# A change to a kernel

A Trainium2 kernel in raw Bass. Each change is traced through the code before it is run; then its result is given, and at the end why.

## The kernel

This version passes the check below. Parts that the changes do not touch are left out, as marked.

~~~python
import math
from contextlib import ExitStack
import concourse.bass as bass
from concourse import mybir
F32 = mybir.dt.float32
F16 = mybir.dt.float16
F32R = mybir.dt.float32r
I32 = mybir.dt.int32
ALU = mybir.AluOpType
ACT = mybir.ActivationFunctionType
AX = mybir.AxisListType
P = 128
EPS = 1e-5
def wait(eng, sem, value):
    if not (isinstance(value, int) and value <= 0):
        eng.wait_ge(sem, value)
def build_layer(nc, x, src, dst, W_l, b_l, W_r, wq, bq, wk, bk, wv, bv, wo, bo,
                Wr, br, W1, b1, W2, b2, gamma, beta, out):
    N, D = x.shape
    E = src.shape[0]
    NE, _, F = W1.shape
    C = D // P
    HD = D // 8
    FC = F // P
    NF = 2 * FC
    QT = 4
    QR = QT * P
    NQ = N // QR
    TAIL = N - NQ * QR
    TAILS = [min(P, TAIL - P * s) for s in range(math.ceil(TAIL / P))]
    BN = 2 * P
    NB = math.ceil(N / BN)
    ET = math.ceil(E / P)
    TB = 34
    LAST = ET - (NB - 1) * TB
    NCH = math.ceil(ET / P)
    TCOLS = NB * TB
    BATCH = [(0, 4), (4, 8), (8, 12), (12, 17), (17, 21), (21, 25), (25, 29), (29, 34)]
    NBT = len(BATCH)
    SLOTS = TB // 2
    PARTS = 2
    XS = 2048.0
    RING = 12992
    WIN = P
    LO = [15 * (k // 2) + 7 * (k % 2) - 60 for k in range(TB)]
    CAP = float(math.ceil(N * 1.25 / NE))
    GW = D + 4
    GT = math.ceil(N / P)
    assert TAIL > 0 and len(TAILS) == 2 and NQ % 2 == 0 and NB % 2 == 1 and BN * (NB - 1) == NQ * QR
    xn_table = nc.dram_tensor("xn_table", (N, PARTS * D), F16).ap()
    y_rows = nc.dram_tensor("y_rows", (N, D), F32).ap()
    x1_rows = nc.dram_tensor("x1_rows", (N, D), F32).ap()
    sum_rows = nc.dram_tensor("sum_rows", ((GT + 1) * P, GW), F32).ap()
    with ExitStack() as ctx:
        def sb(name, shape, dtype=F32):
            return ctx.enter_context(nc.sbuf_tensor(name, shape, dtype))
        def sem(name):
            return ctx.enter_context(nc.semaphore(name))
        YT = NB * C * BN - (BN - TAIL)
        yT = sb("yT", [P, YT])
        with nc.sbuf_tensor("mats", [P, 6 * C * D], F32) as mats, nc.sbuf_tensor("edges", [P, 2 * TCOLS], F32) as edges, \
                nc.sbuf_tensor("ring", [P, RING], F32) as ring:
            pass
        W1_lo_t = sb("W1_lo_t", [P, 2 * C * F], F32R)
        sb("rest_of_mats", [P, 6 * C * D - 2 * C * F])
        W2_lo_t = sb("W2_lo_t", [P, NF * D], F32R)
        sb("rest_of_edges", [P, 2 * TCOLS - NF * D])
        HS = 4
        PART_WORDS = 2 * C * F + NF * D + 4 * C * QR + 2 * HS * QR
        parts = sb("parts", [P, PART_WORDS], F32R)
        sb("rest_of_ring", [P, RING - PART_WORDS])
        ohh = sb("ohh", [P, SLOTS * WIN], F16)
        work = sb("work", [P, 9 * 512])
        bl_b, bo_b, gamma_b, beta_b = sb("bl_b", [P, D]), sb("bo_b", [P, D]), sb("gamma_b", [P, D]), sb("beta_b", [P, D])
        M_s, KS_s = sb("M_s", [P, C, D]), sb("KS_s", [P, C, P])
        Wr_s = sb("Wr_s", [P, C, NE])
        bq_c, bq1_c = sb("bq_c", [P, C]), sb("bq1_c", [P, C])
        br_r = sb("br_r", [1, NE])
# ... lines 79 to 84 stand in the diff
        cntp = sb("cntp", [P, 1])
        idxb = sb("idxb", [P, TB], I32)
        mv, bst = sb("mv", [P, QT, 2]), sb("bst", [P, QT, 6])
        rstd2, nmr2 = sb("rstd2", [P, QT]), sb("nmr2", [P, QT])
        rc = sb("rc", [P, BN])
        idx = edges[:, 0:TCOLS].bitcast(I32)
        rel = edges[:, TCOLS:2 * TCOLS]
        def mat(n):
            return mats[:, n * C * D:(n + 1) * C * D].rearrange("p (c d) -> p c d", c=C)
        wk_s, wq_s, wv_s, wo_s, wlT, wrT = (mat(n) for n in range(6))
        msgs = ring[:, 0:TB * PARTS * D // 2].bitcast(F16).rearrange("p (k s d) -> p k s d", s=PARTS, d=D)
        oh = ohh[:, :].rearrange("p (k w) -> p k w", w=WIN)
        at = {"yT": 8 * C * BN, "ring": 0}
        def early(n, whole="yT"):
            at[whole] += n
            return (yT if whole == "yT" else ring)[:, at[whole] - n:at[whole]]
        KXW = D + 1
        xin = [early(QT * D).rearrange("p (s d) -> p s d", d=D) for _ in range(2)]
        xnb = [early(QT * KXW).rearrange("p (s d) -> p s d", d=KXW) for _ in range(2)]
        xTb = [early(C * QR).rearrange("p (c t) -> p c t", c=C) for _ in range(2)]
        xp = [early(QT * PARTS * D // 2, "ring").bitcast(F16).rearrange("p (s d) -> p s d", d=PARTS * D) for _ in range(2)]
        xs = early(QT * D, "ring").rearrange("p (s d) -> p s d", d=D)
        kb1 = [early(2 * D) for _ in range(2)]
        ek = [early(2 * D) for _ in range(2)]
        phi = early(QT * D).rearrange("p (s d) -> p s d", d=D)
        kx_s = early(C * KXW).rearrange("p (c d) -> p c d", c=C)
        kxT = early(C * D).rearrange("p (c d) -> p c d", c=C)
        ks_r = early(D)[0:1, :]
        kvT = early(C * P).rearrange("p (c d) -> p c d", c=C)
        inside = [early(TCOLS) for _ in range(2)]
        raw = inside[0][:, 0:NCH * P].bitcast(I32).rearrange("p (c e) -> p c e", e=P)
        rawf = inside[1][:, 0:NCH * P].rearrange("p (c e) -> p c e", e=P)
        offs = early(TCOLS, "ring").bitcast(I32)
        b1k_b = early(D)
        bv_r = early(D)[0:1, :]
        mask = early(P)
        warm = early(1)
        iota_i = early(WIN).bitcast(I32)
        zeros = early(GW, "ring")
        wraw = [early(C * D).rearrange("p (c d) -> p c d", c=C) for _ in range(2)]
        g_parts = early(PARTS * D // 2, "ring").bitcast(F16)
        g_row = early(GW, "ring")
        g_src = early(1, "ring").bitcast(I32)
        g_dst = early(1, "ring")
        g_dsts = early(P, "ring")
        g_same = early(P, "ring")
        g_before = early(P, "ring")
        g_later = early(P, "ring")
        g_dup, g_pad, g_dup2, g_gap, g_dump = (early(1, "ring") for _ in range(5))
        g_dump_i, g_to = early(1, "ring").bitcast(I32), early(1, "ring").bitcast(I32)
        g_sum = early(GW, "ring")
        g_back = early(GW, "ring")
        g_cnt = early(1, "ring")
        g_mean = early(D, "ring")
        g_out = early(PARTS * D // 2, "ring").bitcast(F16)
        g_node_i, g_node = early(NB, "ring").bitcast(I32), early(NB, "ring")
        g_p, g_ra, g_rb, g_rc = (early(1, "ring") for _ in range(4))
        assert at["yT"] <= YT and at["ring"] <= RING
        xr, xn2, xT2, pq, qb, aggS, r0, x1, yr = (work[:, n * 512:(n + 1) * 512] for n in range(9))
        late_at = [0, PART_WORDS]
        def late(n, dtype=F32):
            k = 0 if dtype == F32R else 1
            late_at[k] += n
            return (parts, ring)[k][:, late_at[k] - n:late_at[k]]
        def w1(v):
            return v.rearrange("p (e c f) -> p e c f", e=2, c=C)
        def w2(v):
            return v.rearrange("p (f d) -> p f d", d=D)
        W1_s, W2_s = w1(mats[:, 0:2 * C * F]), w2(edges[:, 0:NF * D])
        W1_lo, W2_lo = w1(W1_lo_t[:, :]), w2(W2_lo_t[:, :])
        W1_hi, W2_hi = w1(late(2 * C * F, F32R)), w2(late(NF * D, F32R))
        y_hi, y_lo = ([late(C * QR, F32R).rearrange("p (c t) -> p c t", c=C) for _ in range(2)] for _ in range(2))
        h_hi, h_lo = ([late(QR, F32R) for _ in range(HS)] for _ in range(2))
        h_full = [late(QR), M_s[:, :, :].rearrange("p c d -> p (c d)")]
        rt = late(16 * NE)[0:1, :].rearrange("a (r n) -> a r n", n=NE)
        ysr, mean_c, gate_b = (late(C) for _ in range(3))
        gates, pick = late(2)[0:1, :], late(2)[0:1, :].bitcast(I32)
        b1_c = late(2 * FC).rearrange("p (e f) -> p e f", e=2)
        assert late_at[0] == PART_WORDS and late_at[1] <= RING
        z = [t.rearrange("p (s d) -> p s d", d=D)
             for t in (mats[:, 2 * C * F:2 * C * F + QT * D], edges[:, NF * D:NF * D + QT * D])]
        b2_b = ohh[:, 0:4 * D].bitcast(F32).rearrange("p (e d) -> p e d", e=2)
        b2a = ohh[:, 4 * D:6 * D].bitcast(F32)
        b2m = ohh[:, 6 * D:8 * D].bitcast(F32)
        y_in = [work[:, u * QT * D:(u + 1) * QT * D].rearrange("p (s d) -> p s d", d=D) for u in range(2)]
        x1_in = [work[:, (2 + u) * QT * D:(3 + u) * QT * D].rearrange("p (s d) -> p s d", d=D) for u in range(2)]
        pa = ctx.enter_context(nc.psum_tensor("pa", [P, 2, 512], F32))
        pc = ctx.enter_context(nc.psum_tensor("pc", [P, 2, 512], F32))
        pd = ctx.enter_context(nc.psum_tensor("pd", [P, 4, 512], F32))
        names = """waits_taken iota_set iota_float mask_step wk_loaded consts_set ident_set raw_padded raw_loaded raw_float raw_turned raw_taken
            flag_a flag_b flag_sum flag_added flag_set w_loaded biases_loaded wlr_turned wlr_taken bias1_set
            x_loaded0 x_loaded1 p1_bn p1_mv p1_rstd p1_stats xs_made hi_made lo_made xn_ready xn_stored0 xn_stored1 xt_turned xt_made
            k_made kb_made ek_made phi_made kx_done kx_taken kxT_made kxT_taken kv_made kv_taken m_made m_taken
            idx_ready gathered0 gathered1 gathered2 gathered3 gathered4 gathered5
            gathered6 gathered7 oh_ready batch_used agg_done agg_taken
            xr_loaded xn2_ready xt2_turned xt2_ready q_made eq_made phq_made nrm_made nrm_eps nrm_rec qhat_made
            cnt_max cnt_rec r0_made r0b_made o_made g1_made x1a_made x1_made d_bn d_mv d_rstd d_stats
            y_made yt_turned yt_ready x1_stored y_stored
            route_step route_exp logits_made ysum_made mean_made picked gates_made gates_spread gates_taken
            w1_loaded0 w1_loaded1 w2_loaded0 w2_loaded1 b2_loaded w1_hi_made w1_split w2_hi_made w2_split yh_made yl_made hh_made hl_made
            l2_done b2_step b2_made yin_loaded0 yin_loaded1 yb_made xb_made
            h_made h_act o5_made z_made f_bn f_mv f_rstd f_stats zn_made f_scaled fin_made out_stored0 out_stored1
            g_iota g_zeroed g_src_set g_loaded g_row_made g_split g_to_made g_taken g_added g_back_loaded g_mean_made g_mean_stored
            g_replaced g_done g_dsts_made g_turned g_same_made g_summed g_consts g_tests g_dup_made g_dup2_made
            g_cnt_made g_rec_made g_index""".split()
        s = {n: sem(n) for n in names}
        def quad_rows(table, q):
            return table[bass.ds(q * QR, QR), :].rearrange("(s p) d -> p s d", p=P)
        def quad_io(eng, table, tile, q, signal, store):
            if isinstance(q, int) and q == NQ:
                pairs = [(tile[0:n, t, :], table[q * QR + t * P:q * QR + t * P + n, :]) for t, n in enumerate(TAILS)]
            else:
                pairs = [(tile[:, :, :], quad_rows(table, q))]
            for a, b in pairs:
                (eng.dma_start(b, a) if store else eng.dma_start(a, b)).then_inc(signal, 16)
        def quad_dmas(q, u):
            if isinstance(q, int) and q == NQ:
                return 16 * (NQ // 2 + len(TAILS))
            return (q - u) * 8 + 16
        def block_io(eng, table, tile, d, signal, store):
            t3 = tile.rearrange("p (s d) -> p s d", d=D)
            if isinstance(d, int) and d == NB - 1:
                pairs = [(t3[0:n, t, :], table[d * BN + t * P:d * BN + t * P + n, :]) for t, n in enumerate(TAILS)]
            else:
                pairs = [(t3, table[bass.ds(d * BN, BN), :].rearrange("(s p) d -> p s d", p=P))]
            for a, b in pairs:
                (eng.dma_start(b, a) if store else eng.dma_start(a, b)).then_inc(signal, 16)
        def block_dmas(d):
            return 16 * (d + len(TAILS)) if isinstance(d, int) and d == NB - 1 else 16 * (d + 1)
        def over_quads(eng, body, peeled=2, after=None):
            def single(q):
                body(q, q % 2)
                if after:
                    after(q)
            for q in range(peeled):
                single(q)
            with eng.Fori(peeled // 2, NQ // 2 - 1) as i:
                body(2 * i, 0)
                body(2 * i + 1, 1)
            for q in range(NQ - 2, NQ + 1):
                single(q)
        LISTS = 6
        def over_blocks(eng, body):
            for b in range(3):
                body(b, b % 2)
            with eng.Fori(1, (NB - 3) // 2) as i:
                body(2 * i + 1, 1)
                body(2 * i + 2, 0)
            for b in range(NB - 2, NB + 1):
                body(b, b % 2)
        def batch_tiles(b, q):
            k0, k1 = BATCH[q]
            return range(k0, min(k1, LAST) if isinstance(b, int) and b == NB - 1 else k1)
        def batch_gathers(b, q):
            k0, k1 = BATCH[q]
            if isinstance(b, int) and b == NB - 1:
                return 16 * ((k1 - k0) * b + len(batch_tiles(b, q)))
            return 16 * (k1 - k0) * (b + 1)
        def is_int(v, n):
            return isinstance(v, int) and v == n
        def whole(q):
            return [(slice(t, t + 1), n) for t, n in enumerate(TAILS)] if is_int(q, NQ) else [(slice(0, QT), P)]
        minus1 = sb("minus1", [P, 1])
        nv, nh, ny = sb("nv", [P, QT]), sb("nh", [P, QT]), sb("ny", [P, QT])
        NEWTON = 3
        RSQRT_STEPS = 3 + 3 * NEWTON
        (R_LG, R_E1, R_RW, R_E2, R_W, R_T, R_W2, R_IO, R_MX1, R_S1, R_MX2, R_S2, R_M, R_I, R_G, R_U) = range(16)
        ROUTE_EXP = (3, 7, 21)
        W_LOADS, B_LOADS = 16 * 6, 16 * 7
        NG = math.ceil(NCH / 4)
        def hbank(f):
            return (pa if f % 4 < 2 else pc)[:, f % 2, :]
        def y_quad(part, q):
            at = q * 2 * C * BN
            if is_int(q, NQ):
                return [(part[:, c, 0:TAIL], yT[:, at + c * BN:at + c * BN + TAIL]) for c in range(C)]
            return [(part.rearrange("p c (b t) -> p b c t", b=2),
                     yT[:, bass.ds(at, 2 * C * BN)].rearrange("p (b c t) -> p b c t", b=2, c=C))]
        def l2_chunks(q, f):
            return (NF - 1) * q + f + 1 if f >= 0 else (NF - 1) * (q - 1) + NF + f + 1
        def bc(v, n):
            return v.unsqueeze(1).to_broadcast([P, n, v.shape[1]])
# ... lines 267 to 276 left out
        assert LO[TILE_B] == P - 1 and LO[TILE_C] > P - 1 and TILE_C < min(LAST, TB)
        SPLITS = 2 * PARTS - 1
        general_sp = None
        def general_pool(pool):
            pool.iota(g_dump_i, pattern=[[0, 1]], base=GT * P, channel_multiplier=1).then_inc(s["g_iota"], 1)
            pool.iota(g_node_i, pattern=[[BN, NB]], base=0, channel_multiplier=1).then_inc(s["g_iota"], 1)
            pool.affine_select(out=g_later, in_=ones[:, :], compare_op=ALU.is_gt, fill=0.0, base=0,
                               pattern=[[-1, P]], channel_multiplier=1).then_inc(s["g_iota"], 1)
            with pool.Fori(0, GT + 1) as t:
                pool.dma_start(sum_rows[bass.ds(t * P, P), :], zeros[:, :]).then_inc(s["g_zeroed"], 16)
            pool.wait_ge(s["g_zeroed"], 16 * (GT + 1))
            with pool.Fori(0, ET) as t:
                pool.wait_ge(s["g_src_set"], t + 1)
                pool.sem_inc(s["waits_taken"], 1)
                pool.indirect_dma_start(out=g_parts, out_offset=None, in_=xn_table[:, :],
                                        in_offset=bass.IndirectOffsetOnAxis(ap=g_src, axis=0))\
# ... lines 293 to 296 left out
                pool.indirect_dma_start(out=sum_rows[:, :], out_offset=bass.IndirectOffsetOnAxis(ap=g_to, axis=0),
                                        in_=g_sum, in_offset=None, compute_op=ALU.add).then_inc(s["g_added"], 16)
                pool.wait_ge(s["g_added"], 16 * t + 16)
            with pool.Fori(0, GT - 1) as t:
                pool.dma_start(g_back, sum_rows[bass.ds(t * P, P), :]).then_inc(s["g_back_loaded"], 16)
                pool.wait_ge(s["g_split"], SPLITS * (t + 1))
                pool.dma_start(xn_table[bass.ds(t * P, P), :], g_out).then_inc(s["g_mean_stored"], 16)
# ... lines 304 to 318 left out
        def general_dve(dve):
# ... lines 320 to 326 left out
            with dve.Fori(0, ET) as t:
                V.tensor_tensor(g_dst, rel[:, bass.ds(t, 1)], offs[:, bass.ds(t, 1)], ALU.add)
                V.tensor_copy(g_src, idx[:, bass.ds(t, 1)]).then_inc(s["g_src_set"], 1)
                dve.wait_ge(s["g_src_set"], t + 1)
                V.tensor_copy(g_dsts, g_dst.to_broadcast([P, P])).then_inc(s["g_dsts_made"], 1)
                dve.wait_ge(s["g_turned"], t + 1)
                V.tensor_scalar(g_same, pa[:, 0, 0:P], g_dst, None, ALU.is_equal).then_inc(s["g_same_made"], 1)
# ... lines 334 to 366 left out
            idx3, rel3 = (v.rearrange("p (b k) -> p b k", k=TB) for v in (idx, rel))
            V.memset(idx, 0)
            V.memset(rel, -1.0)
# ... lines 370 to 376 left out
            V.tensor_scalar(g_rc, g_p, P - 1.0, BN - LO[TILE_C], ALU.is_equal, ALU.mult)
# ... lines 378 to 384 left out
            for tile, v in ((TILE_A, g_p), (TILE_B, g_rb), (TILE_C, g_rc)):
                V.tensor_copy(rel3[:, :, tile], v.to_broadcast([P, NB]))
            V.tensor_copy(idxb[:, :], idx[:, 0:TB]).then_inc(s["g_replaced"], 1)
# ... lines 388 to 390 left out
        def _(sp):
# ... lines 392 to 440 left out
            for n, e in enumerate(chosen):
                sp.dma_start(W1_s[:, n, :, :], W1[bass.ds(e, 1), :, :].rearrange("a (c p) f -> p (a c) f", p=P))\
                    .then_inc(s[f"w1_loaded{n}"], 16)
                sp.dma_start(b1_c[:, n, :], b1[bass.ds(e, 1), :].rearrange("a (c p) -> p (a c)", p=P),
                             allow_slow_non_contiguous=True)\
                    .then_inc(s[f"w1_loaded{n}"], 16)
                sp.dma_start(W2_s[:, n * FC:(n + 1) * FC, :],
                             W2[bass.ds(e, 1), :, :].rearrange("a (c p) d -> p (a c) d", p=P))\
                    .then_inc(s[f"w2_loaded{n}"], 16)
            for n, e in enumerate(chosen):
                sp.dma_start(b2_b[:, n, :], b2[bass.ds(e, 1), :].rearrange("a d -> (a d)").partition_broadcast(P))\
# ... lines 452 to 469 left out
        def _(pool):
            pool.iota(iota_i, pattern=[[1, WIN]], base=0, channel_multiplier=0).then_inc(s["iota_set"], 1)
# ... lines 472 to 477 left out
            pool.iota(offs[:, :], pattern=[[BN, NB], [15, TB // 2], [7, 2]], base=LO[0], channel_multiplier=0)\
# ... lines 479 to 495 left out
            def stage3(b, u):
                if is_int(b, NB):
                    return
                for q in range(NBT):
# ... lines 500 to 504 left out
                    for k in batch_tiles(b, q):
                        pool.indirect_dma_start(
                            out=msgs[:, k, :, :].rearrange("p s d -> p (s d)"), out_offset=None, in_=xn_table[:, :],
                            in_offset=bass.IndirectOffsetOnAxis(ap=idxb[:, k:k + 1], axis=0))\
                            .then_inc(s[f"gathered{q}"], 16)
            over_blocks(pool, stage3)
            def stage5(q, u):
# ... lines 512 to 516 left out
                pool.tensor_tensor(y_in[u][:, 0:n, :], y_in[u][:, 0:n, :],
                                   b2m[:, :].unsqueeze(1).to_broadcast([P, n, D]), ALU.add).then_inc(s["yb_made"], 1)
                pool.tensor_tensor(x1_in[u][:, 0:n, :], x1_in[u][:, 0:n, :],
                                   beta_b[:, :].unsqueeze(1).to_broadcast([P, n, D]), ALU.add)\
# ... lines 521 to 523 left out
            def finish(q, u):
                n = len(TAILS) if is_int(q, NQ) else QT
                pool.wait_ge(s["zn_made"], q + 1)
                pool.tensor_tensor(z[u][:, 0:n, :], z[u][:, 0:n, :],
                                   gamma_b[:, :].unsqueeze(1).to_broadcast([P, n, D]), ALU.mult)\
# ... lines 529 to 536 left out
        def _(act):
# ... lines 538 to 541 left out
            def normalise(q, u):
# ... lines 543 to 547 left out
                for t, n in tiles:
                    col = q * QT + t
                    ins = nc.scalar.activation(xnb[u][0:n, t, 0:D], xin[u][0:n, t, :], ACT.Identity,
                                               bias=nmr_a[0:n, bass.ds(col, 1)], scale=rstd_a[0:n, bass.ds(col, 1)])
# ... lines 552 to 573 left out
            def indices(b, q):
                ks = batch_tiles(b, q)
                if not ks:
# ... lines 577 to 579 left out
                nc.scalar.activation(idxb[:, ks[0]:ks[-1] + 1], idx[:, bass.ds(b * TB + ks[0], len(ks))], ACT.Copy)\
# ... lines 581 to 599 left out
            def block_xn(b):
                act.wait_ge(s["xr_loaded"], block_dmas(b))
                wait(act, s["r0_made"], b)
                for t, n in block_tiles(b):
                    col = b * 2 + t
                    ins = nc.scalar.activation(xn2[0:n, t * D:(t + 1) * D], xr[0:n, t * D:(t + 1) * D], ACT.Identity,
                                               bias=nmr_a[0:n, bass.ds(col, 1)], scale=rstd_a[0:n, bass.ds(col, 1)])
                ins.then_inc(s["xn2_ready"], 1)
            def block_xnT(b):
                act.wait_ge(s["xt2_turned"], b + 1)
                w = TAIL if is_int(b, NB - 1) else BN
                nc.scalar.activation(pair(xT2)[:, :, 0:w], pair(pd[:, 0, :])[:, :, 0:w], ACT.Copy)\
                    .then_inc(s["xt2_ready"], 1)
            def block_queries(b):
# ... lines 614 to 616 left out
                for c in range(C):
                    nc.scalar.activation(pq[:, c * BN:(c + 1) * BN], pd[:, 1, c * BN:(c + 1) * BN], ACT.Exp,
                                         bias=bq_c[:, c:c + 1])
                for c in range(C):
                    ins = nc.scalar.activation(qb[:, c * BN:(c + 1) * BN], pd[:, 1, c * BN:(c + 1) * BN],
# ... lines 622 to 631 left out
            def block_yT(d):
                act.wait_ge(s["yt_turned"], d + 1)
                w = TAIL if is_int(d, NB - 1) else BN
                for c in range(C):
                    ins = nc.scalar.activation(yT[:, bass.ds(d * C * BN + c * BN, w)], pd[:, 1, c * BN:c * BN + w],
                                               ACT.Copy, accum_out=ysum[:, c, bass.ds(d, 1)])
# ... lines 638 to 700 left out
        def _(pe):
            mm = nc.tensor.matmul
            def add_keys(q, u):
                tiles = list(enumerate(TAILS)) if is_int(q, NQ) else [(t, P) for t in range(QT)]
                for t, n in tiles:
                    if t % 2 == 0:
                        pe.wait_ge(s["phi_made"], 2 * q + t // 2 + 1)
                    for c in range(C):
                        ins = mm(pc[:, c, 0:KXW], phi[0:n, t, c * P:(c + 1) * P], xnb[u][0:n, t, :],
# ... lines 710 to 779 left out
            def turn_xn(d):
                pe.wait_ge(s["xn2_ready"], d + 1)
                wait(pe, s["nrm_eps"], d)
                for h in range(2):
                    n = TAILS[h] if is_int(d, NB - 1) else P
                    for c in range(C):
                        ins = nc.tensor.transpose(pd[:, 0, c * BN + h * P:c * BN + h * P + n],
                                                  xn2[0:n, h * D + c * P:h * D + (c + 1) * P], ident[0:n, 0:n])
                ins.then_inc(s["xt2_turned"], 1)
            def queries(d):
                pe.wait_ge(s["xt2_ready"], d + 1)
                wait(pe, s["yt_ready"], d - 1)
                for o in range(C):
                    for c in range(C):
                        ins = mm(pd[:, 1, o * BN:(o + 1) * BN], wq_s[:, c, o * P:(o + 1) * P],
                                 xT2[:, c * BN:(c + 1) * BN], start=c == 0, stop=c == C - 1)
                ins.then_inc(s["q_made"], 1)
            def normalizers(d):
                pe.wait_ge(s["phq_made"], d + 1)
                for c in range(C):
                    ins = mm(pd[:, 0, c * BN:(c + 1) * BN], KS_s[:, c, :], pq[:, c * BN:(c + 1) * BN],
                             start=True, stop=True)
                ins.then_inc(s["nrm_made"], 1)
            def products(d):
                wait(pe, s["x1_made"], d)
                for a, w, at in ((xT2, wrT, 0), (pq, M_s, D), (aggS, wlT, 0)):
# ... lines 806 to 809 left out
                    for h in range(2):
                        for c in range(C):
                            ins = mm(pd[:, 2 + h, at:at + D], a[:, c * BN + h * P:c * BN + (h + 1) * P], w[:, c, :],
# ... lines 813 to 815 left out
            def turn_y(d):
# ... lines 817 to 819 left out
                for h in range(2):
                    n = TAILS[h] if is_int(d, NB - 1) else P
                    for c in range(C):
                        ins = nc.tensor.transpose(pd[:, 1, c * BN + h * P:c * BN + h * P + n],
# ... lines 824 to 826 left out
            def stage3(b, u):
# ... lines 828 to 832 left out
                for q in range(NBT):
                    ks = batch_tiles(b, q)
                    for k in ks:
# ... lines 836 to 838 left out
                        if k == ks[0]:
                            pe.wait_ge(s["oh_ready"], NBT * b + q + 1)
                            pe.wait_ge(s[f"gathered{q}"], batch_gathers(b, q))
                        slot = k % SLOTS
                        parts = []
                        for db in (-1, 0, 1):
                            c0, c1 = max(LO[k], db * BN), min(LO[k] + WIN, (db + 1) * BN)
                            if c0 < c1 and not (db < 0 and is_int(b, 0)) and not (db > 0 and last_block):
                                parts.append((db, c0 - db * BN, c1 - db * BN, c0 - LO[k]))
                        for db, c0, c1, o0 in parts:
                            v = (u + db) % 2
                            first = (db == 1 and LO[k - 1] + WIN <= BN) or (is_int(b, 0) and k == 0)
# ... lines 851 to 854 left out
                            for c in range(C):
                                for part in range(PARTS):
                                    mm(pa[:, v, c * BN + c0:c * BN + c1], msgs[:, k, part, c * P:(c + 1) * P],
                                       oh[:, slot, o0:o1], start=first and c == 0 and part == 0, stop=closing,
                                       skip_group_check=True)
                            ins = mm(pc[:, v, c0:c1], ones_h[:, :], oh[:, slot, o0:o1], start=first, stop=closing,
# ... lines 861 to 863 left out
                    if ks and not (last_block and ks[-1] == LAST - 1):
# ... lines 865 to 915 left out
        def _(dve):
# ... lines 917 to 922 left out
            V.memset(rel[:, NCH * P:TCOLS], -1.0)
# ... lines 924 to 957 left out
                for n in range(NEWTON):
                    then(V.tensor_tensor(h, yi, yi, ALU.mult))
                    then(V.scalar_tensor_tensor(out=h, in0=h, scalar=-0.5, in1=v, op0=ALU.mult, op1=ALU.mult))
                    then(V.scalar_tensor_tensor(out=ys if n == NEWTON - 1 else yi, in0=h, scalar=1.5, in1=yi,
                                                op0=ALU.add, op1=ALU.mult))
                V.scalar_tensor_tensor(out=nm, in0=mv[:, 0:k, 0], scalar=-1.0, in1=rs, op0=ALU.mult, op1=ALU.mult)\
                    .then_inc(s[done], 1)
            def add_bias(q, pr):
                if pr == 0:
                    wait(dve, s["phi_made"], 2 * q)
                dve.wait_ge(s["k_made"], 2 * q + pr + 1)
                V.tensor_tensor(pair(kb1[pr]), pair(pd[:, 2 + pr, :]), bc(b1k_b[:, :], 2), ALU.add)\
                    .then_inc(s["kb_made"], 1)
            def feature(q, pr):
                dve.wait_ge(s["ek_made"], 2 * q + pr + 1)
                V.scalar_tensor_tensor(out=phi[:, 2 * pr:2 * pr + 2, :], in0=pair(ek[pr]), scalar=1.0,
                                       in1=pair(kb1[pr]), op0=ALU.min, op1=ALU.max).then_inc(s["phi_made"], 1)
            def quad_stats(q, u, fill=()):
                tiles = list(enumerate(TAILS)) if is_int(q, NQ) else [(t, P) for t in range(QT)]
                dve.wait_ge(s[f"x_loaded{u}"], quad_dmas(q, u))
                row_stats([(xin[u][0:n, t, :], n) for t, n in tiles], "p1_bn", "p1_mv", "p1_rstd", "p1_stats", q + 1,
                          rstd_a[:, bass.ds(q * QT, len(tiles))], nmr_a[:, bass.ds(q * QT, len(tiles))], fill)
            def stage1(q, u):
                def second_pair():
                    feature(q, 0)
                    add_bias(q, 1)
                if is_int(q, 0):
                    dve.wait_ge(s["bias1_set"], 1)
                if not (isinstance(q, int) and q + 2 > NQ):
                    quad_stats(q + 2, u, [(RSQRT_STEPS - 3, lambda: add_bias(q, 0)), (RSQRT_STEPS, second_pair)])
                    feature(q, 1)
                elif q < NQ:
                    add_bias(q, 0)
                    second_pair()
                    feature(q, 1)
                else:
                    add_bias(q, 0)
                    feature(q, 0)
            def float_list(n):
                dve.wait_ge(s["raw_loaded"], 48 * (n + 1))
                V.tensor_copy(rawf, raw).then_inc(s["raw_float"], 1)
                if n == 0:
                    dve.wait_ge(s["raw_float"], 1)
                    V.memset(raw[:, NCH - 1, :], 0).then_inc(s["raw_padded"], 1)
            def take_list(n, groups):
                if n == 0:
                    dve.wait_ge(s["iota_set"], 2)
                for g in groups:
                    w = min(4, NCH - 4 * g) * P
                    cols = slice(4 * g * P, 4 * g * P + w)
                    dve.wait_ge(s["raw_turned"], NG * n + g + 1)
                    if n == 0:
                        ins = V.tensor_tensor(rel[:, cols], pa[:, g % 2, 0:w], offs[:, cols], ALU.subtract)
                    else:
                        ins = V.tensor_copy(idx[:, cols], pa[:, g % 2, 0:w])
                    ins.then_inc(s["raw_taken"], 1)
            def lists(q):
                if q == 0:
                    float_list(0)
                if 1 <= q <= 4:
                    take_list((q - 1) // 2, range(NG // 2) if q % 2 else range(NG // 2, NG))
                if q == 2:
                    float_list(1)
                if q == 5:
                    dve.wait_ge(s["wlr_turned"], 1)
                    V.tensor_copy(wlT[:, :, :], pair(pa[:, 0, :]))
                    V.tensor_copy(wrT[:, :, :], pair(pa[:, 1, :])).then_inc(s["wlr_taken"], 1)
                    V.tensor_scalar(bq1_c[:, :], bq_c[:, :], 1.0, None, ALU.add)
                    dve.wait_ge(s["raw_taken"], 2 * NG)
                    dve.wait_ge(s["raw_float"], 2)
                    V.tensor_scalar(inside[0], rel, 0.0, None, ALU.is_ge).then_inc(s["flag_a"], 1)
                if q == NQ - 2:
                    dve.wait_ge(s["flag_a"], 1)
                    V.scalar_tensor_tensor(out=inside[1], in0=rel, scalar=WIN - 1.0, in1=inside[0], op0=ALU.is_le,
                                           op1=ALU.mult).then_inc(s["flag_b"], 1)
                    dve.wait_ge(s["flag_b"], 1)
                    V.tensor_reduce(cntp[:, :], inside[1], AX.X, ALU.add).then_inc(s["flag_sum"], 1)
                if q == NQ - 1:
                    dve.wait_ge(s["flag_added"], 1)
                    V.tensor_scalar(flag[:, :], pa[0:1, 0, 0:1], float(E), None, ALU.is_lt).then_inc(s["flag_set"], 1)
            quad_stats(0, 0)
            quad_stats(1, 1)
            dve.wait_ge(s["iota_set"], 1)
            V.tensor_copy(iota_f[:, :], iota_i).then_inc(s["iota_float"], 1)
            dve.wait_ge(s["wk_loaded"], 32)
            V.tensor_scalar(b1k_b[:, :], b1k_b[:, :], 1.0, None, ALU.add).then_inc(s["bias1_set"], 1)
            over_quads(dve, stage1, LISTS, lists)
            dve.wait_ge(s["kx_done"], NQ + 1)
            V.tensor_copy(kx_s, pc[:, :, 0:KXW]).then_inc(s["kx_taken"], 1)
            dve.wait_ge(s["kx_taken"], 1)
            for c in range(C):
                V.tensor_scalar(KS_s[:, c, :], mask, kx_s[:, c, D:D + 1], None, ALU.mult)
            dve.wait_ge(s["kxT_made"], 1)
            V.tensor_copy(kxT, pair(pd[:, 0, :]))
            V.tensor_copy(ks_r, pd[0:1, 1, 0:D]).then_inc(s["kxT_taken"], 1)
            dve.wait_ge(s["kv_made"], 1)
            V.tensor_tensor(kvT, pair(pd[:, 2, 0:C * P]), bc(mask, 2), ALU.mult).then_inc(s["kv_taken"], 1)
            dve.wait_ge(s["m_made"], 1)
            V.tensor_copy(M_s[:, :, :], pair(pd[:, 3, :])).then_inc(s["m_taken"], 1)
            if_general(dve, general_dve)
# ... lines 1058 to 1072 stand in the diff
                wait(dve, s["x1_made"], d)
                wait(dve, s["agg_taken"], d)
                V.tensor_scalar(rc[:, :], pc[:, u, 0:BN], 1.0, XS, ALU.max, ALU.mult).then_inc(s["cnt_max"], 1)
                dve.wait_ge(s["cnt_max"], d + 1)
                V.reciprocal(rc[:, :], rc[:, :]).then_inc(s["cnt_rec"], 1)
                dve.wait_ge(s["cnt_rec"], d + 1)
                V.tensor_tensor(pair(aggS), pair(pa[:, u, :]), bc(rc[:, :], 2), ALU.mult)\
                    .then_inc(s["agg_taken"], 1)
            def middle(d):
                dve.wait_ge(s["o_made"], d + 1)
                V.tensor_tensor(pair(aggS), pd[:, 2:4, 0:D], bc(bl_b[:, :], 2), ALU.add).then_inc(s["g1_made"], 1)
                dve.wait_ge(s["g1_made"], d + 1)
                dve.wait_ge(s["r0b_made"], d + 1)
                V.scalar_tensor_tensor(out=aggS, in0=aggS, scalar=0.0, in1=r0, op0=ALU.max, op1=ALU.add)\
                    .then_inc(s["x1a_made"], 1)
                dve.wait_ge(s["x1a_made"], d + 1)
                wait(dve, s["x1_stored"], 16 * d)
                wait(dve, s["y_made"], d)
                V.tensor_tensor(pair(x1), pair(aggS), pd[:, 2:4, D:2 * D], ALU.add).then_inc(s["x1_made"], 1)
            def middle_stats(d):
                dve.wait_ge(s["x1_made"], d + 1)
                rows = TAILS if is_int(d, NB - 1) else [P, P]
                row_stats([(x1[0:n, t * D:(t + 1) * D], n) for t, n in enumerate(rows)],
                          "d_bn", "d_mv", "d_rstd", "d_stats", d + 1, rstd2[:, 0:2], nmr2[:, 0:2])
            def residual(b):
                dve.wait_ge(s["xn2_ready"], b + 1)
                wait(dve, s["x1a_made"], b)
                V.tensor_tensor(r0, xr, xn2, ALU.add).then_inc(s["r0_made"], 1)
                dve.wait_ge(s["r0_made"], b + 1)
                V.tensor_tensor(pair(r0), pair(r0), bc(bo_b[:, :], 2), ALU.add).then_inc(s["r0b_made"], 1)
            def query_features(b):
                dve.wait_ge(s["eq_made"], b + 1)
                V.scalar_tensor_tensor(out=pq, in0=pq, scalar=1.0, in1=qb, op0=ALU.min, op1=ALU.max)\
                    .then_inc(s["phq_made"], 1)
            def normalise_queries(b):
                dve.wait_ge(s["nrm_made"], b + 1)
                V.tensor_scalar(qb, pd[:, 0, :], 1e-6, None, ALU.add).then_inc(s["nrm_eps"], 1)
                dve.wait_ge(s["nrm_eps"], b + 1)
                V.reciprocal(qb, qb).then_inc(s["nrm_rec"], 1)
                dve.wait_ge(s["nrm_rec"], b + 1)
                V.tensor_tensor(pq, pq, qb, ALU.mult).then_inc(s["qhat_made"], 1)
            def stage3(b, u):
                d = b - 1
                if is_int(b, NB):
                    neighbours(d, 1 - u)
                    middle(d)
                    middle_stats(d)
                    return
                for q in range(NBT // 2):
                    one_hots(b, q)
                if not is_int(b, 0):
                    neighbours(d, 1 - u)
                one_hots(b, 4)
                one_hots(b, 5)
                if not is_int(b, 0):
                    middle(d)
                residual(b)
                if not is_int(b, 0):
                    middle_stats(d)
                one_hots(b, 6)
                query_features(b)
                one_hots(b, 7)
                normalise_queries(b)
            over_blocks(dve, stage3)
            dve.wait_ge(s["yt_ready"], NB)
            V.tensor_reduce(ysr[:, :], ysum[:, :, :], AX.X, ALU.add).then_inc(s["ysum_made"], 1)
            dve.wait_ge(s["ysum_made"], 1)
            V.tensor_scalar(mean_c[:, :], ysr[:, :], 1.0 / N, None, ALU.mult).then_inc(s["mean_made"], 1)
            V.tensor_copy(rt[:, R_IO, :], iota_f[0:1, 0:NE])
            steps = [0]
            def step(ins):
                steps[0] += 1
                ins.then_inc(s["route_step"], 1)
                dve.wait_ge(s["route_step"], steps[0])
            def row(n, w=NE, at=0):
                return rt[:, n, at:at + w]
            dve.wait_ge(s["logits_made"], 1)
            step(V.tensor_tensor(row(R_LG), pd[0:1, 0, 0:NE], br_r[:, :], ALU.add))
            step(V.tensor_reduce(row(R_MX1, 1), row(R_LG), AX.X, ALU.max))
            step(V.tensor_scalar(row(R_MX1, 1), row(R_MX1, 1), -1.0, None, ALU.mult))
            assert steps[0] == ROUTE_EXP[0]
            dve.wait_ge(s["route_exp"], 1)
            step(V.reciprocal(row(R_S1, 1), row(R_S1, 1)))
            step(V.tensor_scalar(row(R_RW), row(R_E1), row(R_S1, 1), CAP / N, ALU.mult, ALU.min))
            step(V.tensor_reduce(row(R_MX2, 1), row(R_RW), AX.X, ALU.max))
            step(V.tensor_scalar(row(R_MX2, 1), row(R_MX2, 1), -1.0, None, ALU.mult))
            assert steps[0] == ROUTE_EXP[1]
            dve.wait_ge(s["route_exp"], 2)
            step(V.reciprocal(row(R_S2, 1), row(R_S2, 1)))
            step(V.tensor_scalar(row(R_W), row(R_E2), row(R_S2, 1), None, ALU.mult))
            step(V.tensor_reduce(row(R_M, 1), row(R_W), AX.X, ALU.max))
            def first_at(values, largest, n):
                step(V.tensor_scalar(row(R_T), values, largest, float(NE), ALU.is_lt, ALU.mult))
                step(V.tensor_tensor(row(R_U), row(R_T), row(R_IO), ALU.add))
                step(V.tensor_reduce(row(R_I, 1, n), row(R_U), AX.X, ALU.min))
            first_at(row(R_W), row(R_M, 1), 0)
            step(V.tensor_scalar(row(R_T), row(R_IO), row(R_I, 1), -2.0, ALU.is_equal, ALU.mult))
            step(V.tensor_tensor(row(R_W2), row(R_W), row(R_T), ALU.add))
            step(V.tensor_reduce(row(R_M, 1, 1), row(R_W2), AX.X, ALU.max))
            first_at(row(R_W2), row(R_M, 1, 1), 1)
            step(V.tensor_tensor(row(R_M, 1, 2), row(R_M, 1, 1), row(R_M, 1, 0), ALU.subtract))
            V.tensor_copy(pick[:, :], row(R_I, 2)).then_inc(s["picked"], 1)
            step(V.tensor_scalar(row(R_G, 1, 2), row(R_M, 1, 2), 1.0, None, ALU.mult))
            assert steps[0] == ROUTE_EXP[2]
            dve.wait_ge(s["route_exp"], 3)
            step(V.tensor_scalar(row(R_G, 1), row(R_G, 1, 1), 1.0, None, ALU.add))
            step(V.reciprocal(gates[:, 0:1], row(R_G, 1)))
            V.tensor_tensor(gates[:, 1:2], gates[:, 0:1], row(R_G, 1, 1), ALU.mult).then_inc(s["gates_made"], 1)
            dve.wait_ge(s["gates_spread"], 1)
            V.tensor_copy(gate_b[:, :], pd[:, 1, 0:2]).then_inc(s["gates_taken"], 1)
            dve.wait_ge(s["gates_taken"], 1)
            def split_y(q, u):
                dve.wait_ge(s["yh_made"], q + 1)
                for (out, v), (hi, _) in zip(y_quad(y_lo[u], q), y_quad(y_hi[u], q)):
                    ins = V.tensor_tensor(out, v, hi, ALU.subtract)
                ins.then_inc(s["yl_made"], 1)
            split_y(0, 0)
            def split_w1(e):
                dve.wait_ge(s["w1_hi_made"], e + 1)
                V.tensor_tensor(W1_lo[:, e, :, :], W1_s[:, e, :, :], W1_hi[:, e, :, :], ALU.subtract)\
                    .then_inc(s["w1_split"], 1)
            def split_w2(e):
                dve.wait_ge(s[f"w2_loaded{e}"], 16)
                fs = slice(e * FC, (e + 1) * FC)
                V.tensor_scalar(W2_hi[:, fs, :], W2_s[:, fs, :], gate_b[:, e:e + 1], None, ALU.mult)\
                    .then_inc(s["w2_hi_made"], 1)
                dve.wait_ge(s["w2_hi_made"], e + 1)
                V.scalar_tensor_tensor(out=W2_lo[:, fs, :], in0=W2_s[:, fs, :], scalar=gate_b[:, e:e + 1],
                                       in1=W2_hi[:, fs, :], op0=ALU.mult, op1=ALU.subtract).then_inc(s["w2_split"], 1)
            def mix_b2():
                dve.wait_ge(s["b2_loaded"], 32)
                V.tensor_scalar(b2a, b2_b[:, 0, :], gate_b[:, 0:1], None, ALU.mult).then_inc(s["b2_step"], 1)
                dve.wait_ge(s["b2_step"], 1)
                V.scalar_tensor_tensor(out=b2m, in0=b2_b[:, 1, :], scalar=gate_b[:, 1:2], in1=b2a, op0=ALU.mult,
                                       op1=ALU.add).then_inc(s["b2_made"], 1)
            split_w1(0)
            split_w2(0)
            def hidden(q, f):
                w = TAIL if is_int(q, NQ) else QR
                dve.wait_ge(s["hh_made"], NF * q + f + 1)
                V.tensor_tensor(h_lo[f % HS][:, 0:w], h_full[f % 2][:, 0:w], h_hi[f % HS][:, 0:w], ALU.subtract)\
                    .then_inc(s["hl_made"], 1)
            def tiles_of(q):
                return list(enumerate(TAILS)) if is_int(q, NQ) else [(t, P) for t in range(QT)]
            def add_y(q, u):
# ... lines 1218 to 1261 left out
~~~

## The check

Each version is built for the chip and then run in the instruction-level simulator with its race detector on. The run must end, and the outputs must be finite and agree with the reference within bounds. A version can fail by a data race, a semaphore race, a deadlock, NaN or inf, wrong values, a read of memory that it has not written, or a refusal by the build. The simulator fills memory that was never written with NaN and refuses most reads of bytes that still belong to an earlier tile.

## Change 1, to the kernel above

~~~diff
--- before.py
+++ after.py
@@ -79,6 +79,7 @@
         ident, ones = sb("ident", [P, P]), sb("ones", [P, P])
         ones_h = sb("ones_h", [P, P], F16)
         iota_f = sb("iota_f", [P, WIN])
+        iota_h = ring[:, RING - WIN // 2:RING].bitcast(F16)
         rstd_a, nmr_a = sb("rstd_a", [P, (NQ + 1) * QT]), sb("nmr_a", [P, (NQ + 1) * QT])
         ysum = sb("ysum", [P, C, NB])
         flag = sb("flag", [1, 1], I32)
@@ -1058,15 +1059,17 @@
             dve.wait_ge(s["iota_float"], 1)
             dve.wait_ge(s["raw_taken"], 2 * NG)
             dve.wait_ge(s["p1_stats"], NQ + 1)
+            V.tensor_copy(iota_h, iota_f[:, :]).then_inc(s["iota_float"], 1)
+            dve.wait_ge(s["iota_float"], 2)
             def one_hots(b, q):
                 ks = batch_tiles(b, q)
                 if not ks:
                     return
                 wait(dve, s["batch_used"], NBT * b + q - NBT // 2 + 1)
-                m, slot = len(ks), ks[0] % SLOTS
-                where = rel[:, bass.ds(b * TB + ks[0], m)].unsqueeze(2).to_broadcast([P, m, WIN])
-                V.tensor_tensor(oh[:, slot:slot + m, :], bc(iota_f[:, :], m), where, ALU.is_equal)\
-                    .then_inc(s["oh_ready"], 1)
+                for k in ks:
+                    ins = V.tensor_scalar(oh[:, k % SLOTS, :], iota_h[:, :], rel[:, bass.ds(b * TB + k, 1)], None,
+                                          ALU.is_equal)
+                ins.then_inc(s["oh_ready"], 1)
             def neighbours(d, u):
                 dve.wait_ge(s["agg_done"], d + 1)
                 wait(dve, s["o_made"], d)
~~~

### Trace

1. Hunks. Hunk 1 adds the name `iota_h = ring[:, RING - WIN // 2:RING].bitcast(F16)`: words 12928 to 12992 of `ring`, 128 fp16 values, no new space. Hunk 2 adds a DVE copy `iota_f` to `iota_h` with a second increment of `iota_float`, and a wait for 2. It then replaces one broadcast `tensor_tensor` per batch by one `tensor_scalar` per tile, touching `oh`, `rel`, `iota_h` and `oh_ready`.

2. Does anything share words 12928 to 12992 while `iota_h` lives? `work` slots are 512 wide and `xT2` holds C blocks of BN = 256, so C = 2 and D = 256. `msgs` ends at TB * PARTS * D // 2 = 34 * 256 = 8704. It is clear of the tail.

3. The early views on `ring`: `xp` 2 * 1024, `xs` 1024, `offs` 34 NB, then the `zeros` and `g_*` views. The fixed part sums to about 5406, plus 36 NB. Reaching 12928 needs NB near 209. `yT` alone would then take about 107000 words per partition, while the Trainium skill's SBUF page gives about 208 KiB usable, or 53248 words. So the early views end well below the tail.

4. The late views do reach it. PART_WORDS = 4F + 4F + 4096 + 4096. F is not printed; F = 512 gives 12288 and leaves 704 words. `h_full[0]` takes 512, `rt` 16 NE; with NE = 8, `rt` ends at 12928. Then `ysr` 12928, `mean_c` 12930, `gate_b` 12932, `gates` 12934, `pick` 12936, `b1_c` 12938 to 12946. These overlap `iota_h`; is the reuse ordered?

5. The last read of `iota_h` is the last non-empty `one_hots` of block NB-1, whose final instruction increments `oh_ready`. PE does `pe.wait_ge(s["oh_ready"], NBT * b + q + 1)`, then aggregates; DVE goes on from `agg_done` through `middle` and the statistics, and the last `yT` copy follows. DVE waits `dve.wait_ge(s["yt_ready"], NB)` before it writes `ysr`. `rt`, `pick` and `gates` are first written later on DVE, and the `b1_c` DMA uses the experts chosen from `pick`. Thus the reuse comes after every reader; a somewhat larger NE would only move `rt` into the same late period.

6. Is the first read of `iota_h` preceded by its write? `iota_f` was filled with `iota_float` going to 1; the printed `dve.wait_ge(s["iota_float"], 1)` precedes the copy, so its source is complete. The copy raises the count to 2 and `dve.wait_ge(s["iota_float"], 2)` stands before any `one_hots`. The increments are 1 then 1, both by DVE, the second issued after a wait on the first. No wait for 1 can be met by the wrong one. Values 0 to 127 are exact in fp16.

7. Batch trips. Batch 0: k = 0..3, slots 0..3. Batch 3: k = 12..16, slots 12..16. Batch 4: k = 17..20, slots 0..3. Batch 7: k = 29..33, slots 12..16. The old slice started at `ks[0] % SLOTS` with `len(ks)` slots: identical. Columns `b * TB + k` match the old range too. In block NB-1 `batch_tiles` cuts at LAST, and an empty batch returns as before.

8. Is one increment on the last tile enough? The skill's PSUM page calls VectorE's queue strict FIFO and says attached updates fire on completion. All four or five writers are DVE instructions in that queue to separate slots, so the final one ends last. `oh_ready` still rises by one per batch, matching NBT * b + q + 1. The `batch_used` wait precedes the whole loop and guards slot reuse.

9. Operand legality: the VectorE page allows a [P, 1] scalar at its own dtype, so fp32 `rel` beside fp16 `iota_h` is accepted. All operands are in SBUF, starting at partition 0. `tensor_scalar` with a pointer and `ALU.is_equal` is also the form of `g_same`. A register-held offset on the scalar appears for ACT in `bias=nmr_a[0:n, bass.ds(col, 1)]`; for a DVE scalar no printed line shows it, which leaves a small build question. Byte starts: 12928 * 4 is aligned.

10. `rel` readers: `raw_taken` 2 * NG is still awaited before the new lines. The general path's ending is left out, but its `rel` writes precede this code on DVE, with a further awaited copy now between. Padding of -1 matches nothing.

11. Forecast: a pass. The riskiest access is `iota_h` over the late `ysr`/`b1_c` words, closed by `dve.wait_ge(s["yt_ready"], NB)`. The remaining doubt is a build refusal of the dynamic scalar.

Verdict before the run: it passes the check (chance of passing: 87 in 100).

### Result

The version passed the check. It also gave the right result on a Trainium2 chip.

## Why change 1 passed

A near version failed with a data race:

~~~text
PsumBankConflict: PSUM bank conflict (core 0): PE WRITE(pc) and the earlier DVE READ(pc) both use PSUM bank 3, partitions 0-31, and nothing orders them: the earlier instruction is DVE instruction #674 and engine PE is only synchronized with DVE instructions through #673.
Prior Instruction I-7314 : DVE TensorTensor wait:S[batch_used]>=4 out=[dt.float16@ohh_set+1536:[[2176, 128], [1, 640]]] in=[dt.float32@pc_set+896:[[1024, 128], [0, 5], [1, 128]], dt.float32@edges_set+1695:[[3332, 128], [1, 5], [0, 128]]] op=AluOpType.is_equal  update:S[oh_ready]++1
[cut]
~~~

From that version to this one (the hunks that bear on the fault; 2 others are left out):

~~~diff
--- before.py
+++ after.py
@@ -80,4 +80,5 @@
         ones_h = sb("ones_h", [P, P], F16)
         iota_f = sb("iota_f", [P, WIN])
+        iota_h = ring[:, RING - WIN // 2:RING].bitcast(F16)
         rstd_a, nmr_a = sb("rstd_a", [P, (NQ + 1) * QT]), sb("nmr_a", [P, (NQ + 1) * QT])
         ysum = sb("ysum", [P, C, NB])
@@ -172,6 +173,4 @@
         pc = ctx.enter_context(nc.psum_tensor("pc", [P, 2, 512], F32))
         pd = ctx.enter_context(nc.psum_tensor("pd", [P, 4, 512], F32))
-        iota_p = [pc[:, u, 512 - WIN:512] for u in range(2)]
-        bo_p = pc[:, 0:2, BN:BN + P]
         names = """waits_taken iota_set iota_float mask_step wk_loaded consts_set ident_set raw_padded raw_loaded raw_float raw_turned raw_taken
             flag_a flag_b flag_sum flag_added flag_set w_loaded biases_loaded wlr_turned wlr_taken bias1_set
@@ -1041,7 +1040,5 @@
             quad_stats(1, 1)
             dve.wait_ge(s["iota_set"], 1)
-            V.tensor_copy(iota_f[:, :], iota_i)
-            V.tensor_copy(iota_p[0], iota_i)
-            V.tensor_copy(iota_p[1], iota_i).then_inc(s["iota_float"], 1)
+            V.tensor_copy(iota_f[:, :], iota_i).then_inc(s["iota_float"], 1)
             dve.wait_ge(s["wk_loaded"], 32)
             V.tensor_scalar(b1k_b[:, :], b1k_b[:, :], 1.0, None, ALU.add).then_inc(s["bias1_set"], 1)
@@ -1063,13 +1060,15 @@
             dve.wait_ge(s["raw_taken"], 2 * NG)
             dve.wait_ge(s["p1_stats"], NQ + 1)
-            def one_hots(b, q, u):
+            V.tensor_copy(iota_h, iota_f[:, :]).then_inc(s["iota_float"], 1)
+            dve.wait_ge(s["iota_float"], 2)
+            def one_hots(b, q):
                 ks = batch_tiles(b, q)
                 if not ks:
                     return
                 wait(dve, s["batch_used"], NBT * b + q - NBT // 2 + 1)
-                m, slot = len(ks), ks[0] % SLOTS
-                where = rel[:, bass.ds(b * TB + ks[0], m)].unsqueeze(2).to_broadcast([P, m, WIN])
-                V.tensor_tensor(oh[:, slot:slot + m, :], bc(iota_p[1 - u], m), where, ALU.is_equal)\
-                    .then_inc(s["oh_ready"], 1)
+                for k in ks:
+                    ins = V.tensor_scalar(oh[:, k % SLOTS, :], iota_h[:, :], rel[:, bass.ds(b * TB + k, 1)], None,
+                                          ALU.is_equal)
+                ins.then_inc(s["oh_ready"], 1)
             def neighbours(d, u):
                 dve.wait_ge(s["agg_done"], d + 1)
~~~

The place where it could most easily have broken is the store of the iota row: bytes, or a PSUM bank, shared with other work.

In the near version the row sat in `iota_p`, part of `pc`, and `bc(iota_p[1 - u], m)` read it. The message's DVE instruction #674 reads `pc_set+896`, which is `pc[:, 1, 384:512]`, with `edges_set+1695`. Row 3332 is 2 * TCOLS, so NB = 49, and 1695 - 1666 = 29: tiles 29 to 33 of block 0. PE writes counts with `mm(pc[:, v, c0:c1], ...)`. LO[25] = 127 and LO[26] = 135, so tile 26 is the first to reach past BN, into `v` = 1. That write is the likely partner; the message, as far as it is printed, names no PE instruction id. Different columns do not help: the skill's PSUM page counts any two engines on one bank and quadrant.

Here `one_hots` reads only `iota_h` and `rel`, both in SBUF, so no DVE read of `pc` remains in it. The original kernel was protected the same way by `iota_f`.

The new row sits at `ring` words 12928 to 12992. Early views end at 5406 + 36 * 49 = 7170 and `msgs` at 8704. Late views that reach it follow `dve.wait_ge(s["yt_ready"], NB)`.

The trace in hindsight. Step 5 decided it, with steps 3 and 6: the tail of `ring` is free until routing, and the row is complete before use. Recounted, 5406, 8704, 704 and 12928 hold.

Step 8, "All four or five writers", is unproven for block NB-1, where `min(k1, LAST)` may cut a batch; the conclusion is unaffected. Its "final one ends last" is inferred from FIFO order, which the skill's PSUM page states for the queue.

Step 4 guessed F = 512 and NE = 8; NE is not printed. Step 10 named the left-out end of the general path, but rested on the awaited copy between. Step 9's open doubt is settled: the build accepted the scalar `rel[:, bass.ds(b * TB + k, 1)]`, and a chip run was right.

To carry over. When a constant operand is moved to spare space, check who else uses that space: in PSUM every engine on the same bank and quadrant, whatever the columns; in SBUF every overlapping view and the wait before its first write.
